# Softmax row sums in the attention phase: longer chains of elementwise adds before the ones-matmul, with the first diagonal step folded in

A Trainium2 kernel in Tile, reviewed for correctness before it was run.

## The reference

~~~python
import numpy as np
import jax
import jax.numpy as jnp
def _softmax(x, axis=-1):
    return jax.nn.softmax(x, axis=axis)
def _gelu(x):
    return jax.nn.gelu(x, approximate=True)
def _silu(x):
    return jax.nn.silu(x)
def _sigmoid(x):
    return jax.nn.sigmoid(x)
def _layernorm(x, axis=-1, eps=1e-05):
    m = jnp.mean(x, axis=axis, keepdims=True)
    v = jnp.var(x, axis=axis, keepdims=True)
    return (x - m) / jnp.sqrt(v + eps)
def _scatter_add(tgt, idx, src, axis=0):
    return tgt.at[idx].add(src)
def _segment_sum(src, seg, n):
    return jax.ops.segment_sum(src, seg, n)
kernel_name = 'mk_cond_seq_d1_seqx_r2_45b632'
def setup_inputs(seed: int=0):
    np.random.seed(seed)
    _w = jnp.asarray
    def _rec_inputs():
        import jax
        import jax.numpy as jnp
        _rk = jax.random.key(seed)
        x = -0.0002928 + 1 * jax.random.normal(jax.random.fold_in(_rk, 1), (2, 2048, 512), jnp.float32)
        _lenS = 2048 - jax.random.randint(jax.random.fold_in(_rk, 7), (2,), 0, max(1, 2048 // 4) + 1, jnp.int32)
        _lenS2 = 2048 - jax.random.randint(jax.random.fold_in(_rk, 8), (2,), 0, max(1, 2048 // 4) + 1, jnp.int32)
        cond_1024 = 0.0061147 + 1.02565 * jax.random.normal(jax.random.fold_in(_rk, 11), (2, 512), jnp.float32)
        return (x, cond_1024)
    x, cond_1024 = _rec_inputs()
    def _L0_cond_setup():
        import jax, jax.numpy as jnp
        import numpy as np
        D = 512
        H = 16
        HD = 4 * D
        B, T = (4, 512)
        EPS = 1e-05
        def _layernorm(x, g, b):
            mu = jnp.mean(x, axis=-1, keepdims=True)
            var = jnp.mean(jnp.square(x - mu), axis=-1, keepdims=True)
            return (x - mu) * jax.lax.rsqrt(var + EPS) * g + b
        def _attention(x, Wqkv, Wproj, bproj):
            b, t, c = x.shape
            hd = c // H
            qkv = (x @ Wqkv).reshape(b, t, 3, H, hd).transpose(2, 0, 3, 1, 4)
            q, k, v = (qkv[0], qkv[1], qkv[2])
            scale = hd ** (-0.5)
            scores = jnp.einsum('bhqd,bhkd->bhqk', q, k) * scale
            causal = jnp.tril(jnp.ones((t, t), bool))
            scores = jnp.where(causal, scores, -jnp.inf)
            attn = jax.nn.softmax(scores, axis=-1)
            out = jnp.einsum('bhqk,bhkd->bhqd', attn, v)
            out = out.transpose(0, 2, 1, 3).reshape(b, t, c)
            return out @ Wproj + bproj
        key = jax.random.key(seed)
        ks = jax.random.split(key, 12)
        s = 0.02
        return {'x': jax.random.normal(ks[0], (B, T, D), jnp.float32), 'condition': jax.random.normal(ks[1], (B, D), jnp.float32), 'Wqkv': jax.random.normal(ks[2], (D, 3 * D), jnp.float32) * s, 'Wproj': jax.random.normal(ks[3], (D, D), jnp.float32) * s, 'bproj': jnp.zeros((D,), jnp.float32), 'W1': jax.random.normal(ks[4], (D, HD), jnp.float32) * s, 'b1': jnp.zeros((HD,), jnp.float32), 'W2': jax.random.normal(ks[5], (HD, D), jnp.float32) * s, 'b2': jnp.zeros((D,), jnp.float32), 'g1': jnp.ones((D,), jnp.float32), 'be1': jnp.zeros((D,), jnp.float32), 'g2': jnp.ones((D,), jnp.float32), 'be2': jnp.zeros((D,), jnp.float32), 'Wada': jax.random.normal(ks[6], (D, 6 * D), jnp.float32) * s, 'bada': jax.random.normal(ks[7], (6 * D,), jnp.float32) * s}
    _L0_cond_all = _L0_cond_setup()
    _L0_cond_in = {k: v for k, v in _L0_cond_all.items() if k in ('Wqkv', 'Wproj', 'bproj', 'W1', 'b1', 'W2', 'b2', 'g1', 'be1', 'g2', 'be2', 'Wada', 'bada')}
    del _L0_cond_all
    return {'x': x, 'cond_1024': cond_1024, 'L0_cond_Wqkv': _L0_cond_in['Wqkv'], 'L0_cond_Wproj': _L0_cond_in['Wproj'], 'L0_cond_bproj': _L0_cond_in['bproj'], 'L0_cond_W1': _L0_cond_in['W1'], 'L0_cond_b1': _L0_cond_in['b1'], 'L0_cond_W2': _L0_cond_in['W2'], 'L0_cond_b2': _L0_cond_in['b2'], 'L0_cond_g1': _L0_cond_in['g1'], 'L0_cond_be1': _L0_cond_in['be1'], 'L0_cond_g2': _L0_cond_in['g2'], 'L0_cond_be2': _L0_cond_in['be2'], 'L0_cond_Wada': _L0_cond_in['Wada'], 'L0_cond_bada': _L0_cond_in['bada']}
def reference(x, cond_1024, L0_cond_Wqkv, L0_cond_Wproj, L0_cond_bproj, L0_cond_W1, L0_cond_b1, L0_cond_W2, L0_cond_b2, L0_cond_g1, L0_cond_be1, L0_cond_g2, L0_cond_be2, L0_cond_Wada, L0_cond_bada):
    import jax
    import jax.numpy as jnp
    def _L0_cond_ref(x, condition, Wqkv, Wproj, bproj, W1, b1, W2, b2, g1, be1, g2, be2, Wada, bada):
        import jax, jax.numpy as jnp
        import numpy as np
        D = 512
        H = 16
        HD = 4 * D
        B, T = (4, 512)
        EPS = 1e-05
        def _layernorm(x, g, b):
            mu = jnp.mean(x, axis=-1, keepdims=True)
            var = jnp.mean(jnp.square(x - mu), axis=-1, keepdims=True)
            return (x - mu) * jax.lax.rsqrt(var + EPS) * g + b
        def _attention(x, Wqkv, Wproj, bproj):
            b, t, c = x.shape
            hd = c // H
            qkv = (x @ Wqkv).reshape(b, t, 3, H, hd).transpose(2, 0, 3, 1, 4)
            q, k, v = (qkv[0], qkv[1], qkv[2])
            scale = hd ** (-0.5)
            scores = jnp.einsum('bhqd,bhkd->bhqk', q, k) * scale
            causal = jnp.tril(jnp.ones((t, t), bool))
            scores = jnp.where(causal, scores, -jnp.inf)
            attn = jax.nn.softmax(scores, axis=-1)
            out = jnp.einsum('bhqk,bhkd->bhqd', attn, v)
            out = out.transpose(0, 2, 1, 3).reshape(b, t, c)
            return out @ Wproj + bproj
        mod = jax.nn.silu(condition) @ Wada + bada
        sh_a, sc_a, gt_a, sh_m, sc_m, gt_m = jnp.split(mod, 6, axis=1)
        xn = _layernorm(x, g1, be1)
        xm = xn * (1.0 + sc_a[:, None, :]) + sh_a[:, None, :]
        x = x + gt_a[:, None, :] * _attention(xm, Wqkv, Wproj, bproj)
        xn = _layernorm(x, g2, be2)
        xm = xn * (1.0 + sc_m[:, None, :]) + sh_m[:, None, :]
        h = jax.nn.gelu(xm @ W1 + b1, approximate=False)
        x = x + gt_m[:, None, :] * (h @ W2 + b2)
        return x
    x = _L0_cond_ref(x, cond_1024, L0_cond_Wqkv, L0_cond_Wproj, L0_cond_bproj, L0_cond_W1, L0_cond_b1, L0_cond_W2, L0_cond_b2, L0_cond_g1, L0_cond_be1, L0_cond_g2, L0_cond_be2, L0_cond_Wada, L0_cond_bada)
    return x
_drawn_inputs = setup_inputs
def setup_inputs(seed=0):
    import zlib
    import numpy as np
    out = dict(_drawn_inputs(seed))
    spreads = {'L0_cond_bproj': (0.0, 0.29),
     'L0_cond_b1': (0.0, 0.536),
     'L0_cond_b2': (0.0, 0.315),
     'L0_cond_g1': (1.0, 0.6),
     'L0_cond_be1': (0.0, 0.8),
     'L0_cond_g2': (1.0, 0.6),
     'L0_cond_be2': (0.0, 0.8)}
    factors = {'L0_cond_Wqkv': 3.22, 'L0_cond_Wproj': 3.374, 'L0_cond_bada': 8.0}
    for name, (base, spread) in spreads.items():
        noise = np.random.default_rng([zlib.crc32(name.encode()), seed]).standard_normal(out[name].shape)
        drawn = base * np.exp(spread * noise) if base else spread * noise
        out[name] = jnp.asarray(drawn.astype(out[name].dtype))
    for name, factor in factors.items():
        out[name] = (out[name] * factor).astype(out[name].dtype)
    return out
~~~

## The kernel before

This version passed the check below.

Parts that the change does not touch are left out, as marked.

~~~python
from contextlib import ExitStack
import concourse.bass as bass
import concourse.tile as tile
from concourse import mybir
from concourse._compat import with_exitstack
from concourse.masks import make_causal_mask, make_identity
F32 = mybir.dt.float32
F32R = mybir.dt.float32r
BF16 = mybir.dt.bfloat16
AF = mybir.ActivationFunctionType
ALU = mybir.AluOpType
AX = mybir.AxisListType
PSUM = bass.MemoryType.PSUM
DRAM = bass.MemoryType.DRAM
P = 128
H = 16
HD = 32
EPS = 1e-5
QB = 512
MT = 512
MASKED = -1e30
@with_exitstack
# ... lines 23 to 41 left out
):
    nc = tc.nc
    B, T, D = x.shape
    HID = W1.shape[1]
    C = D // P
    FC = HID // P
    NT = T // P
    HC = P // HD
    TQ = QB // P
    NQ = T // QB
    MTT = MT // P
    NG = T // MT
    LAG = 2
    E_BUFS = 12
    EE_BUFS = 12
    AHEAD = 3
    const = ctx.enter_context(tc.tile_pool(name="const", bufs=1))
    dram = ctx.enter_context(tc.tile_pool(name="scratch", bufs=1, space=DRAM))
    def pool(name, bufs=1, **kw):
        return tc.tile_pool(name=name, bufs=bufs, reuse_waits="tile", **kw)
    bp_cm = pool("batch")
    bp = bp_cm.__enter__()
    ident = const.tile([P, P], F32, tag="ident", name="ident")
    make_identity(nc, ident)
    causal = bp.tile([P, QB], F32, tag="causal", name="causal")
    nc.gpsimd.memset(causal[:, : QB - P], 0.0)
    make_causal_mask(nc, causal[:, QB - P :], mask_val=MASKED)
    ones = bp.tile([P, P], F32, tag="ones", name="ones")
    nc.gpsimd.memset(ones, 1.0)
    eps = const.tile([P, 1], F32, tag="eps", name="eps")
    nc.gpsimd.memset(eps, EPS)
    sel = bp.tile([P, P], F32R, tag="sel", name="sel")
    nc.vector.tensor_scalar(sel, ones, -1.0, None, ALU.mult)
    tmask = bp.tile([P, TQ + 1], F32, tag="tmask", name="tmask")
    nc.vector.tensor_reduce(
        tmask[:, :TQ],
        ident.rearrange("p (h t l) -> p t h l", h=HC, l=2)[:, :TQ],
        axis=AX.XY,
        op=ALU.add,
    )
    nc.vector.tensor_copy(tmask[:, TQ:], tmask[:, TQ - 1 : TQ])
    fold, mhl = [], []
    for n in range(2):
        f = bp.tile([P, QB + P], F32R, tag=f"fold{n}", name=f"fold{n}")
        fold.append(f)
    for n in range(AHEAD + 1):
        m = bp.tile([P, HC, HD], F32R, tag=f"mhl{n}", name=f"mhl{n}")
        nc.vector.memset(m.bitcast(F32), 0.0)
        mhl.append(m)
    pickc = const.tile([P, 2, B], F32, tag="pickc", name="pickc")
    pick = const.tile([P, 2, B, P], F32, tag="pick", name="pick")
# ... lines 93 to 96 left out
    first_sqrt = const.tile([P, 1], F32, tag="first", name="first")
    nc.scalar.activation(first_sqrt, eps, AF.Sqrt)
    cols = const.tile([P, 64], F32, tag="cols", name="cols")
    mod = const.tile([P, 6, C, B], F32, tag="mod", name="mod")
    modr = const.tile([P, D], F32, tag="modr", name="modr")
    nc.gpsimd.memset(modr, 0.0)
    a1 = const.tile([P, C, B], F32, tag="a1", name="a1")
    c1 = const.tile([P, C, B], F32, tag="c1", name="c1")
    a2 = const.tile([P, C, B], F32, tag="a2", name="a2")
    c2 = const.tile([P, C, B], F32, tag="c2", name="c2")
    mv1 = const.tile([P, B * NT, 2], F32, tag="mv1", name="mv1")
    rstd1 = const.tile([P, B * NT], F32, tag="rstd1", name="rstd1")
    mv2 = const.tile([P, B * NT, 2], F32, tag="mv2", name="mv2")
    rstd2 = const.tile([P, B * NT], F32, tag="rstd2", name="rstd2")
    bgate = bp.tile([P, D], F32, tag="bgate", name="bgate")
# ... lines 112 to 117 left out
    qd = [
        [dram.tile([2, P, T], F32, tag=f"q{b}{c}", name=f"q{b}{c}") for c in range(C)]
        for b in range(B)
    ]
    kd = [
        [dram.tile([2, P, T], F32, tag=f"k{b}{c}", name=f"k{b}{c}") for c in range(C)]
# ... lines 124 to 126 left out
    sums_d, inv_d = [
        [dram.tile([C * NQ, HC, QB], F32, tag=f"{t}{b}", name=f"{t}{b}") for b in range(B)]
        for t in ("sum", "inv")
    ]
    wide_d = [
        [dram.tile([P, C, QB], F32, tag=f"wide{b}{i}", name=f"wide{b}{i}") for i in range(NQ)]
        for b in range(B)
    ]
    od = [
        [dram.tile([P, C, QB], F32, tag=f"o{b}{i}", name=f"o{b}{i}") for i in range(NQ)]
        for b in range(B)
    ]
    x1d = [
        dram.tile([P, D], F32, tag=f"x1d{n}", name=f"x1d{n}") for n in range(B * NT)
    ]
    w1d = [
        dram.tile([P, 7, C // 2, P], F32, tag=f"w1d{f}", name=f"w1d{f}")
        for f in range(FC // 2)
    ]
    w2d = dram.tile([P, FC // 2, 7, D // 2], F32, tag="w2d", name="w2d")
# ... lines 147 to 158 left out
    def stats(pool_, xt, n, mv, keep=False):
        st = pool_.tile([P, 6], F32, tag="stat", name="stat", bufs=2)
# ... lines 161 to 167 left out
    def rows_of(psum, r, b, tag):
        ps = psum.tile([P, D], F32, tag=tag, name="ps_rows")
        mm(ps, pick[:, r, b, :], modr, start=True, stop=True)
        return ps
    def transposed(pool_, psum, xts, n0, mv, rstd, a, c, b, dst):
        count = len(xts)
        per = 512 // (count * P)
        xns = []
        for t, xt in enumerate(xts):
            xn = pool_.tile([P, D], F32, tag="xn", name="xn", bufs=3)
# ... lines 178 to 180 left out
            )
            xns.append(xn)
        banks = []
        for cc in range(0, C, per):
            ps = psum.tile([P, per, count * P], F32, tag="mm", name="ps_xt")
            for ci in range(per):
                for t in range(count):
# ... lines 188 to 190 left out
                    )
            banks.append(ps)
        def modulate():
            for k in range(C):
                src = banks[k // per][:, k % per, :]
                if k % 2 == 0:
# ... lines 197 to 199 left out
                    )
                else:
                    nc.scalar.activation(
                        dst[:, k, :], src, AF.Identity,
                        bias=c[:, k, b : b + 1], scale=a[:, k, b : b + 1],
                    )
        return modulate
    units = []
    for c in range(C):
        order = range(NQ) if c == 0 else (0, 2, 1, 3)
        units += [(c, i) for i in order]
    last_order = [i for _, i in units[-NQ:]]
    def cost(w, masked):
        return w + 250 if masked else w + 190
    ps_s_cm = pool("ps_s", bufs=2, space=PSUM)
    ps_sp = ps_s_cm.__enter__()
    class Row:
        def __init__(self, b):
            self.b = b
            self.vv = bp.tile([P, NT, D], F32, tag="vv", name="vv")
            self.kst, self.qst, self.pools = {}, {}, {0: bp}
            self.at = 0
            self.todo = [
                (u, h, t, kb)
                for u, (_, i) in enumerate(units)
                for h in range(HC)
                for t in range(TQ)
                for kb in range(i + 1)
            ]
# ... lines 229 to 231 left out
        def load_keys(self, c, g, n=1):
            tok = slice(g * MT, (g + n) * MT)
            if g == 0:
                self.kst[c] = self.pools[c % 2].tile(
                    [P, HC, T], F32R, tag=f"kst{c % 2}", name="kst"
                )
            for r in range(4):
# ... lines 239 to 242 left out
        def load_queries(self, u):
            c, i = units[u]
            t = bp.tile([P, HC, QB], F32R, tag="qst", name="qst", bufs=AHEAD + 1)
            for r in range(4):
# ... lines 247 to 253 left out
        def load_sums(self, u0, u1):
            w = (u1 - u0) * HC * QB // P
            tag = "r" if u1 - u0 > 1 else "r1"
            self.r = bp.tile([P, w], F32, tag=tag, name="r")
            nc.sync.dma_start(self.r, self.flat(sums_d, u0, u1))
# ... lines 259 to 264 left out
        def widen(self, u, dst=None):
            c, i = units[u]
            dst = wide_d[self.b][i][:, c, :] if dst is None else dst
            nc.sync.dma_start(
                dst,
                inv_d[self.b][u].unsqueeze(1).to_broadcast([HC, HD, QB]),
            )
        def inverses(self, u, n):
# ... lines 273 to 275 left out
            if (k, n) == (0, 2):
                self.load_sums(0, n_early)
            elif (k, n) == (1, 2):
                self.invert(0, n_early)
                self.early = sorted(
                    range(n_early), key=lambda v: last_order.index(units[v][1])
                )
            elif k and (k > 1 or n > 2) and self.early:
                self.widen(self.early.pop(0))
            if k and n == 3:
                self.load_sums(u - 1, u)
            elif k and n == 6:
                self.invert(u - 1, u)
                self.widen(u - 1)
        def old_queries(self):
            t = bp.tile([P, HC, QB], F32R, tag="qst", name="qst", bufs=AHEAD + 1)
            return t.bitcast(F32)
        def prefetch(self):
            st = bp.tile([P, HC, T], F32R, tag="kst0", name="kst")
# ... lines 295 to 298 left out
            ]
            self.xt_s = [st[:, (2 * C + n) * QB : (2 * C + n + 1) * QB] for n in range(TQ)]
            self.wproj = st[:, 3 * C * QB :].rearrange("p (c d) -> p c d", c=C)
            t = self.old_queries()
            self.next_s = [t[:, n, :] for n in range(TQ)]
            b = self.b
            nc.sync.dma_start(self.wproj, Wproj.rearrange("(c p) f -> p c f", p=P))
            nc.sync.dma_start(bgate, bproj.partition_broadcast(P))
            nc.sync.dma_start(self.at_s[0], od[b][last_order[0]])
            for t in range(TQ):
                nc.sync.dma_start(self.xt_s[t], x_rows(b * NT + last_order[0] * TQ + t))
            for t in range(TQ):
                if b + 1 < B:
                    nc.sync.dma_start(self.next_s[t], x_rows((b + 1) * NT + t))
                else:
                    nc.sync.dma_start(self.next_s[t], x1d[t])
            nc.sync.dma_start(self.at_s[1], od[b][last_order[1]])
        def prepare(self, n):
            if n == 3:
                self.prefetch()
            elif n == 5:
                ps = rows_of(ps_sp, 0, self.b, "s")
                self.rb_s = [self.old_queries() for _ in range(2)]
# ... lines 322 to 333 left out
        def width(self, u, h, t, kb):
            last = kb == units[u][1]
            return ((t + 1) * P if last else QB), last
        def bank(self, u, h, t, kb, s):
            c, i = units[u]
            w, last = self.width(u, h, t, kb)
            mx = self.mx
            mm(
# ... lines 342 to 346 left out
            )
            m = mx[:, h * TQ + t, kb : kb + 1]
            if last:
                junk = bp.tile([P, QB], BF16, tag="junk", name="junk")
# ... lines 351 to 353 left out
                )
            else:
                nc.vector.tensor_reduce(m, s[:, :w], axis=AX.X, op=ALU.max)
            self.spent += cost(w, last)
        def split(self, u, mx, s):
            hl = mhl[u % (AHEAD + 1)][:, :, : 2 * TQ].rearrange(
                "p h (t l) -> p h t l", l=2
            )
            mx = mx.rearrange("p (h t) n -> p h t n", h=HC)
            m = s[:, : HC * TQ].rearrange("p (h t) -> p h t", h=HC)
            nc.vector.tensor_reduce(m, mx, axis=AX.X, op=ALU.max)
            nc.vector.tensor_reduce(hl[:, :, :, 0], mx, axis=AX.X, op=ALU.max)
# ... lines 366 to 376 left out
        def score(self, n, borrow=None):
            for k in range(n):
                if borrow and k % 2 == 0:
                    s = borrow()
                else:
                    s = ps_sp.tile([P, QB], F32, tag="s", name="s")
                item = self.todo.pop(0)
                u = item[0]
                if self.mx is None:
                    self.mx = bp.tile(
                        [P, HC * TQ, units[u][1] + 1], F32, tag="mx", name="mx", bufs=3
                    )
                self.bank(*item, s)
                if not self.todo or self.todo[0][0] != u:
                    self.split(u, self.mx, s)
                    self.mx = None
                    self.at += 1
        def rows(self, u):
            assert u < self.at and u == self.rows_made
            self.rows_made += 1
            ps = ps_sp.tile([P, P], F32, tag="s", name="ps_m")
# ... lines 398 to 400 left out
            nc.vector.tensor_tensor(
                fold[u % 2].rearrange("p (t q) -> p t q", t=TQ + 1),
                ps.unsqueeze(1).to_broadcast([P, TQ + 1, P]),
                tmask.unsqueeze(2).to_broadcast([P, TQ + 1, P]),
                ALU.mult,
            )
    cum, spent = [], 0
    for _, i in units:
        spent += HC * sum(
            cost(QB, False) * i + cost((t + 1) * P, True) for t in range(TQ)
        )
        cum.append(spent)
    def attention_phase(row):
        b, vv, kst, qst = row.b, row.vv, row.kst, row.qst
        with pool(f"att{b}") as ap, pool(
            f"ps_st{b}", bufs=HC, space=PSUM
        ) as ps_stp, pool(f"ps_o{b}", space=PSUM) as ps_op:
            row.pools[1] = ap
            n_bank = [0]
            def scores_t(u, step, n):
                def st_bank():
                    n_bank[0] += u == len(units) - 1
                    if n_bank[0] % 6 >= HC:
                        return ps_sp.tile([P, QB], F32, tag="s", name="st")
                    return ps_stp.tile([P, QB], F32, tag="st", name="st")
                c, i = units[u]
                tiles = steps_of[u][step]
                q0 = tiles[0][1]
                w = sum(QB - q for _, q in tiles)
                sts, es = [], []
                for h in range(HC):
                    g = slice(h * HD, (h + 1) * HD)
                    st = st_bank()
                    mm(
                        st[:, :w], sel[g, :], fold[u % 2][g, q0 : q0 + w],
                        start=True, stop=False,
                    )
                    sts.append(st)
                for h in range(HC):
                    at = 0
                    for j, q in tiles:
                        mm(
                            sts[h][:, at : at + QB - q],
                            kst[c][:, h, j * P : (j + 1) * P],
                            qst[u][:, h, q:],
                            start=False, stop=at + QB - q == w,
                        )
                        at += QB - q
                    e = ap.tile([P, QB], F32, tag="e", name="e", bufs=E_BUFS)
                    act(nc.scalar.activation(e[:, :w], sts[h][:, :w], AF.Exp))
                    if tiles[0][0] >= i * TQ:
                        d = e.rearrange("p (t k) -> p t k", k=P)[:, 0 : TQ : TQ - 1, :]
                        d = d[:, : len(tiles), :]
                        act(
                            nc.gpsimd.affine_select(
                                d, d, pattern=[[0, len(tiles)], [1, P]],
                                compare_op=ALU.is_ge, fill=0.0,
                                base=0, channel_multiplier=-1,
                            )
                        )
                    es.append(e)
                    if h < 2 and n >= 3 or h >= HC - n and n < 3:
                        row.score(1)
                if n >= 3:
                    row.score(1, st_bank)
                    row.score(min(n, HC) - 3)
                return es, max(0, n - HC)
            def new_sums():
                return [
                    ap.tile([P, QB], F32, tag="ee", name="ee", bufs=EE_BUFS)
                    for _ in range(HC)
                ]
            def add(u, h, dst, x, y):
                engine = nc.vector if u == len(units) - 1 else nc.gpsimd
                act(engine.tensor_tensor(dst, x, y, ALU.add))
            def pair_sums(u, es0, es1):
                out = new_sums()
                for h in range(HC):
                    add(u, h, out[h], es0[h], es1[h])
                return out
            def four_sums(u, ee0, ee1, heads):
                for h in heads:
                    add(u, h, ee0[h], ee0[h], ee1[h])
            def products(dst, lhs, es, q0, at, first, last):
                for h in range(HC):
                    mm(
                        dst[h * HD : (h + 1) * HD, q0:], lhs(h),
                        es[h][:, at : at + QB - q0], start=first, stop=last,
                    )
            def finish(u, o, sm):
                c, i = units[u]
                ot = ap.tile([P, QB], F32, tag="ot", name="ot", bufs=2)
                act(nc.scalar.copy(ot, o))
                sums = ap.tile([P, QB], F32, tag="sums", name="sums", bufs=2)
                act(nc.scalar.copy(sums, sm))
                nc.sync.dma_start(sums_d[b][u], sums[0:P:HD, :])
                nc.sync.dma_start(od[b][i][:, c, :], ot)
            pending = []
            now = 0
            def flush(upto):
                while pending and pending[0][0] <= upto:
                    pending.pop(0)[1]()
            steps_of = [
                [[(j, 0)] for j in range(i * TQ + 1)]
                + [[(i * TQ + 1, P), (i * TQ + 3, 3 * P)], [(i * TQ + 2, 2 * P)]]
                for _, i in units
            ]
            weight = []
            for u, (c, i) in enumerate(units):
                for n, tiles in enumerate(steps_of[u]):
                    w = sum(QB - q for _, q in tiles)
                    weight.append(1250 + (12 if n < i * TQ else 14) * w // 2)
            starts = [sum(len(s) for s in steps_of[:u]) for u in range(len(units) + 1)]
            def due(u, step):
                rate, past = 0.0, weight[step]
                for v in range(u + 1, len(units)):
                    left = sum(weight[step : max(step + 1, starts[v] - 3)])
                    rate = max(rate, (cum[v] - row.spent) / left)
                return row.spent + rate * past
            for u, (c, i) in enumerate(units):
                if NQ <= u + AHEAD < len(units):
                    row.load_queries(u + AHEAD)
                if u % NQ == 0 and c + 1 < C:
                    row.load_keys(c + 1, 0, NG)
                steps = len(steps_of[u])
                for n_step, tiles in enumerate(steps_of[u]):
                    last = n_step == steps - 1
                    if n_step == 0:
                        summed, later = set(), []
                        o = ps_op.tile([P, QB], F32, tag="o", name="o")
                        sm = ps_op.tile([P, QB], F32, tag="sm", name="sm")
                    ready = row.at
                    n = row.count(
                        due(u, starts[u] + n_step) - QB // 2, u + AHEAD - (n_step < 2)
                    )
                    es, rest = scores_t(u, n_step, n)
                    rest = len(row.todo) - rest
                    make_rows = False
                    if u + 1 < len(units) and row.rows_made == u + 1:
                        if last:
                            row.score(row.count(cum[-1], u + 1))
                        make_rows = last or (ready > u + 1 and n_step >= 1)
                    row.inverses(u, n_step)
                    if u == len(units) - 1:
                        row.prepare(n_step)
                    flush(now)
                    if make_rows:
                        row.rows(u + 1)
                    row.score(max(0, len(row.todo) - rest))
                    def tile_by_tile(dst, lhs, es, tiles, first, last):
                        at = 0
                        for n, (j, q) in enumerate(tiles):
                            products(
                                dst, lambda h: lhs(j, h), es, q, at,
                                first and n == 0, last and n == len(tiles) - 1,
                            )
                            at += QB - q
                    def values(es=es, tiles=tiles, c=c, o=o, first=n_step == 0, last=last):
                        tile_by_tile(
                            o,
                            lambda j, h: vv[:, j, (c * HC + h) * HD : (c * HC + h + 1) * HD],
                            es, tiles, first, last,
                        )
                    def row_sums(es, last, tiles=((0, 0),), sm=sm, summed=summed):
                        first = not summed
                        summed.add(len(summed))
                        tile_by_tile(sm, lambda j, h: ones[:, :HD], es, tiles, first, last)
                    if later:
                        four_sums(u, *later.pop(0))
                    pending.append((now + LAG, values))
                    if n_step >= i * TQ:
                        pending.append(
                            (
                                now + LAG,
                                lambda f=row_sums, es=es, tiles=tiles, last=last: f(
                                    es, last, tiles
                                ),
                            )
                        )
                    elif n_step % 2 == 0:
                        even = es
                    else:
                        ee = pair_sums(u, even, es)
                        if n_step % 4 == 1:
                            ee0 = ee
                        else:
                            end = n_step + 1 == i * TQ
                            for heads in ([(0, 1), (2, 3)] if end else [range(HC)]):
                                later.append((ee0, ee, heads))
                            pending.append(
                                (
                                    now + LAG + 2 + end,
                                    lambda f=row_sums, ee=ee0: f(ee, False),
                                )
                            )
                    if last:
                        pending.append((now + LAG, lambda u=u, o=o, sm=sm: finish(u, o, sm)))
                    pending.sort(key=lambda p: p[0])
                    now += 1
            flush(now + LAG)
    class Qkv:
        def __init__(self, row, qp, psum):
            self.row, self.qp, self.psum = row, qp, psum
            self.xts, self.xmT = {}, {}
            self.w = qp.tile([P, C, 3 * D], F32, tag="wqkv", name="wqkv")
        def load_x(self, g):
            xts = []
            for t in range(MTT):
                xt = self.qp.tile([P, D], F32, tag="x", name="x", bufs=4)
                nc.sync.dma_start(xt, x_rows(self.row.b * NT + g * MTT + t))
                xts.append(xt)
            self.xts[g] = xts
        def load_w(self, queue):
            w_v = Wqkv.rearrange("(c p) f -> p c f", p=P)
            for f in range(0, 3 * D, D):
                act(queue.dma_start(self.w[:, :, f : f + D], w_v[:, :, f : f + D]))
        def stats(self, g, t, keep=False):
            n0 = self.row.b * NT + g * MTT
            stats(self.qp, self.xts[g][t], n0 + t, mv1, keep)
            if t == MTT - 1:
                inv_std(mv1, rstd1, n0, n0 + MTT)
        def norm(self, g, j):
            b = self.row.b
            if j == 0:
# ... lines 625 to 627 left out
                self.xmT[g] = self.qp.tile([P, C, MT], F32, tag="xmT", name="xmT", bufs=2)
# ... lines 629 to 633 left out
        def group(self, g, hp, between, among):
# ... lines 635 to 638 left out
            for f in range(C):
                for which in range(2):
                    ps = psum.tile([P, MT], F32, tag="mm", name="ps_qk")
# ... lines 642 to 648 left out
                    hl = hp.tile([P, 2, MT], F32R, tag="hl", name="hl", bufs=2)
                    scale = HD**-0.5 if which == 0 else 1.0
                    nc.scalar.activation(hl[:, 0, :], ps, AF.Copy, scale=scale)
                    nc.vector.scalar_tensor_tensor(
                        hl[:, 1, :], ps, scale, hl[:, 0, :].bitcast(F32),
                        ALU.mult, ALU.subtract,
                    )
                    dst = (qd if which == 0 else kd)[b][f]
                    nc.sync.dma_start(
                        dst[:, :, tok].rearrange("l p t -> p l t"), hl.bitcast(F32)
# ... lines 659 to 664 left out
            for t in range(MTT):
                ps = psum.tile([P, D], F32, tag="mm", name="ps_v")
# ... lines 667 to 675 left out
        def run(self, hp, also):
            row = self.row
            for g in range(NG):
                def between(n):
                    if g + 1 < NG:
                        if n == 0 and g + 1 not in self.xts:
                            self.load_x(g + 1)
                        if n in (5, 8):
                            self.norm(g + 1, n // 8)()
                    also(g, n)
                def among(n, k):
                    if g > 0 and n >= 2:
                        past = 4 * (n - 2) + k + 1
                        if g == 1:
                            row.score(row.count(cum[0] * past / 40, 0))
                        else:
                            past += 40 * (g - 2)
                            row.score(
                                row.count(
                                    cum[0] + (cum[2] - cum[0]) * past / 80,
                                    1 if g == 2 and n < 7 else 2,
                                )
                            )
# ... lines 699 to 703 left out
    class Quarters:
# ... lines 705 to 722 left out
        def store(self):
            while self.to:
                dst, w = self.to.pop()
                nc.gpsimd.dma_start(dst, w)
        def step(self):
            self.store()
            f, self.at = self.at, self.at + 1
            if f >= FC:
                return
            if not self.rooms:
                self.rooms = self.more_rooms()
            w = self.rooms.pop(0).rearrange("p (n c d) -> p n c d", n=7, d=P)
            for n, src in zip((2, 1, 6, 5), self.quarters(f)):
                nc.gpsimd.dma_start(w[:, n], src)
# ... lines 737 to 744 left out
            if f < FC // 2:
                self.to.append((w1d[f], w))
            else:
                self.to.append(
                    (w2d[:, f - FC // 2], w.rearrange("p n c d -> p n (c d)"))
                )
    def project_phase(row, psum, between):
        b = row.b
        with pool(f"proj{b}") as pp:
            n = 0
            ats = list(row.at_s)
            rbs = {1: row.rb_s[1], 2: row.old_queries(), 3: row.rb_s[0]}
            rows_x = [b * NT + i * TQ + t for i in last_order for t in range(TQ)]
            xts = list(row.xt_s)
            def tokens(upto):
                while len(xts) < min(upto, NT):
                    xt = pp.tile([P, D], F32, tag="xt", name="xt", bufs=6)
                    nc.sync.dma_start(xt, x_rows(rows_x[len(xts)]))
                    xts.append(xt)
            row.load_sums(len(units) - 1, len(units))
            tokens(TQ + 6)
            for k, i in enumerate(last_order):
                if k in (0, 1):
                    at = pp.tile([P, C, QB], F32, tag="at", name="at", bufs=2)
                    nc.sync.dma_start(at, od[b][last_order[k + 2]])
                    ats.append(at)
                at = ats[k]
                for t in range(TQ):
                    if n == 0:
# ... lines 774 to 776 left out
                        )
                    elif n == 3:
                        row.invert(len(units) - 1, len(units))
                    elif n == 4:
                        row.widen(len(units) - 1, rbs[3][:, C - 1, :])
                    tokens(n + 6)
                    nt, xt = rows_x[n], xts[n]
                    act(nc.gpsimd.tensor_tensor(xt, xt, bgate, ALU.add))
                    ps = psum.tile([P, D], F32, tag="mm", name="ps_o")
# ... lines 786 to 804 left out
    ) as ps_mm:
        rows = wp.tile([n_rows, P], F32, tag="rows", name="rows")
# ... lines 807 to 818 left out
        def load_wada(s0, s1):
            w = wp.tile([P, 2, C, D], F32, tag="wada", name="wada")
            if s0 % 3 == 2:
                mr = modr
            else:
                mr = wp.tile([P, D], F32, tag="mr", name="mr")
# ... lines 825 to 838 left out
        ps_c = ps_mm.tile([P, n_rows], F32, tag="mm", name="ps_c")
        transpose(ps_c, rows)
        nc.vector.tensor_copy(cols[:, :n_rows], ps_c)
        sc = wp.tile([P, C, HD], F32, tag="sc", name="sc")
        nc.vector.memset(sc, 0.0)
        def modulation(s0):
            w, mr = wada.pop(s0)
            ps = ps_sp.tile([P, D], F32, tag="s", name="ps_mod")
            for k in range(C // 2):
# ... lines 848 to 858 left out
            ps_t = ps_sp.tile([P, C, 2, B], F32, tag="s", name="ps_modt")
# ... lines 860 to 886 left out
        def also(g, n):
            if g == NG - 1 and n % 2 == 0:
                quarters.step()
            if g == 0 and n == 2:
                load_wada(2, 5)
            elif g == 1 and n == 3:
                modulation(2)
                load_wada(3, 4)
            elif g == 2 and n == 3:
                modulation(3)
                scale_shift(a2, c2, r_g2, r_be2, 3, 4)
        quarters = Quarters()
        with pool("hl0") as hp:
            def rooms():
                w = wp.tile([P, 2 * C * D], F32, tag="wada", name="w7")
# ... lines 902 to 907 left out
    with pool("qkv1") as qp, pool("ps_qkv1", bufs=6, space=PSUM) as ps_mm:
# ... lines 909 to 925 left out
        with pool("hl1") as hp:
            quarters.more_rooms = lambda: [
                hp.tile([P, piece], F32, tag="w7", name="w7", bufs=2)
# ... lines 929 to 934 left out
    NM = B * T // (2 * MT)
    HF = FC // 2
    HK = C // 2
    with ExitStack() as mlp:
# ... lines 939 to 941 left out
        xm = wp.tile([P, C, 2, MT], F32, tag="xm", name="xm")
        sx = wp.tile([P, 5, HK, MT], F32, tag="sx", name="sx")
# ... lines 944 to 961 left out
        def load_w1(f):
            w = wp.tile([P, HF * 2 * P], F32, tag="w7", name="w7", bufs=2)
# ... lines 964 to 966 left out
        def load_w2(n):
            w = wp.tile([P, HF * 2 * P], F32, tag="w7", name="w7", bufs=2)
# ... lines 969 to 971 left out
        gb = wp.tile([P, C, B], F32, tag="gb", name="gb")
        gbias = wp.tile([P, C, B], F32, tag="gbias", name="gbias")
        def gate_columns():
            ps = ps_op.tile([P, C, B], F32, tag="o", name="ps_g")
# ... lines 976 to 1003 left out
        def spare():
            return mp.tile([P, MT], F32, tag="c", name="c", bufs=8)
# ... lines 1006 to 1009 left out
        def hidden(f, w, h):
            def product(n, x):
                ps = ps_mm.tile([P, MT], F32, tag="mm", name="ps_h")
# ... lines 1013 to 1038 left out
        def tail(m, h, yt, w2s, between, among):
            b = m * 2 * MT // T
            yt += [
                [
                    mp.tile([P, MT], F32, tag="yt", name="yt", bufs=2 * C)
# ... lines 1044 to 1049 left out
            def products(n, operand, each):
                w = w2s.pop(0)
                xs = [operand(f) for f in range(HF)]
                for dd in range(HK):
                    ps = ps_mm.tile([P, MT], F32, tag="mm", name="ps_y")
# ... lines 1055 to 1062 left out
                if n + 2 < 7:
                    w2s.append(load_w2(ORDER[n + 2]))
                else:
                    w7.append(load_w1(n + 2 - 7))
            def summed(x, y, op):
                tiles = []
                for f in range(0, HF, 2):
                    t = mp.tile([P, 2, MT], F32, tag="sh", name="sh", bufs=5)
# ... lines 1071 to 1074 left out
                    nc.vector.tensor_tensor(t, a, b_, op)
                    tiles.append(t)
                return lambda f: tiles[f // 2][:, f % 2, :]
            def done(chunk, g):
                nc.scalar.activation(
# ... lines 1080 to 1106 left out
            b11, b12, b21, b22 = (0, 0), (1, 0), (0, 1), (1, 1)
            products(0, lambda f: hid(0, 0, f), p2)
            products(1, lambda f: hid(1, 1, f), p5)
            products(2, summed(b21, b11, ALU.subtract), p4)
            products(3, summed(b12, b22, ALU.subtract), p3)
# ... lines 1112 to 1114 left out
        ORDER = (4, 3, 1, 2, 0, 5, 6)
        def residual(m, g, tag):
            xts = []
            for t in range(MTT):
                xt = mp.tile([P, D], F32, tag=tag, name=tag, bufs=MTT)
                nc.sync.dma_start(xt, x1d[(2 * m + g) * MTT + t])
                xts.append(xt)
            return xts
        def rows_out(m, yt, g, xts, parts, last):
            for t in range(MTT):
                ps = ps_op.tile([P, D], F32, tag="o", name="ps_o")
                for lo, hi in parts:
                    for k in range(lo, hi):
                        transpose(
# ... lines 1129 to 1131 left out
                    nc.vector.tensor_tensor(xts[t][:, d], ps[:, d], xts[t][:, d], ALU.add)
                if last:
                    n = (2 * m + g) * MTT + t
                    t0 = (n % NT) * P
                    nc.sync.dma_start(out[n // NT, t0 : t0 + P, :], xts[t])
        ready = None
        for m in range(NM):
            h = [
                [
                    mp.tile([P, 4, MT], F32, tag="h4", name="h4", bufs=2 * FC // 4)
# ... lines 1142 to 1146 left out
            for f in range(HF):
                hidden(f, w7.pop(0), h)
                if f + 2 < HF:
                    w7.append(load_w1(f + 2))
                else:
                    w2s.append(load_w2(ORDER[f + 2 - HF]))
                if ready and f in (1, 2):
# ... lines 1154 to 1157 left out
            if m + 1 < NM:
                def load_pair(n):
                    xts = []
                    for k in range(2):
                        x1 = mp.tile([P, D], F32, tag="x1", name="x1", bufs=4)
# ... lines 1163 to 1188 left out
_INS = [
# ... lines 1190 to 1193 left out
_OUTS = [((2, 2048, 512), "float32")]
def kernel(**inputs):
# ... lines 1196 to 1202 left out
    for name in _INS:
        a = _np.ascontiguousarray(inputs[name])
        arrays[f"in_{name}_dram"] = a
        args.append(
            nc.dram_tensor(
# ... lines 1208 to 1210 left out
    for i, (shape, dtype) in enumerate(_OUTS):
        dt = _mybir.dt.from_np(_np.dtype(dtype))
        args.append(nc.dram_tensor(f"out_{i}_dram", shape, dt, kind="ExternalOutput").ap())
# ... lines 1214 to 1218 left out
~~~

## The change

The change moves softmax-denominator work from TensorE to GpSimd. In every unit with off-diagonal key blocks, except the last unit, pair sums of exponentials are added into a running `chain` of two, four or three pairs, according to the query block. The full-width diagonal step also joins the final chain, so one ones-matmul per head replaces several. The narrower diagonal steps keep their own row sums, with the first of them delayed so that the full-width chain opens the accumulation.

~~~diff
--- before.py
+++ after.py
@@ -477,9 +477,9 @@
                 out = new_sums()
                 for h in range(HC):
                     add(u, h, out[h], es0[h], es1[h])
                 return out
-            def four_sums(u, ee0, ee1, heads):
+            def add_to(u, ee0, ee1, heads):
                 for h in heads:
                     add(u, h, ee0[h], ee0[h], ee1[h])
             def products(dst, lhs, es, q0, at, first, last):
                 for h in range(HC):
@@ -526,8 +526,10 @@
                 for n_step, tiles in enumerate(steps_of[u]):
                     last = n_step == steps - 1
                     if n_step == 0:
                         summed, later = set(), []
+                        chained = 0 < i and u < len(units) - 1
+                        chain_of = {2: 4, 3: 3}.get(i, 2) if chained else 2
                         o = ps_op.tile([P, QB], F32, tag="o", name="o")
                         sm = ps_op.tile([P, QB], F32, tag="sm", name="sm")
                     ready = row.at
                     n = row.count(
@@ -565,14 +567,16 @@
                         first = not summed
                         summed.add(len(summed))
                         tile_by_tile(sm, lambda j, h: ones[:, :HD], es, tiles, first, last)
                     if later:
-                        four_sums(u, *later.pop(0))
+                        add_to(u, *later.pop(0))
                     pending.append((now + LAG, values))
-                    if n_step >= i * TQ:
+                    if n_step == i * TQ and chained:
+                        later.append((chain, es, range(HC)))
+                    elif n_step >= i * TQ:
                         pending.append(
                             (
-                                now + LAG,
+                                now + LAG + (chained and not last),
                                 lambda f=row_sums, es=es, tiles=tiles, last=last: f(
                                     es, last, tiles
                                 ),
                             )
@@ -580,20 +584,25 @@
                     elif n_step % 2 == 0:
                         even = es
                     else:
                         ee = pair_sums(u, even, es)
-                        if n_step % 4 == 1:
-                            ee0 = ee
+                        k = n_step // 2 % chain_of
+                        if k == 0:
+                            chain = ee
                         else:
                             end = n_step + 1 == i * TQ
-                            for heads in ([(0, 1), (2, 3)] if end else [range(HC)]):
-                                later.append((ee0, ee, heads))
-                            pending.append(
-                                (
-                                    now + LAG + 2 + end,
-                                    lambda f=row_sums, ee=ee0: f(ee, False),
+                            parts = [range(HC)]
+                            if end and not chained:
+                                parts = [(0, 1), (2, 3)]
+                            for heads in parts:
+                                later.append((chain, ee, heads))
+                            if k == chain_of - 1:
+                                pending.append(
+                                    (
+                                        now + LAG + 2 + end,
+                                        lambda f=row_sums, ee=chain: f(ee, False),
+                                    )
                                 )
-                            )
                     if last:
                         pending.append((now + LAG, lambda u=u, o=o, sm=sm: finish(u, o, sm)))
                     pending.sort(key=lambda p: p[0])
                     now += 1
~~~

## The check

The check is the build for the chip, then a run in the instruction-level simulator with its race detector on. The run must end, and the outputs must be finite and agree with the reference within bounds. The ways it can end:

A. it passes
B. a data race: two accesses to the same memory (SBUF, PSUM or DRAM) that nothing orders, a PSUM bank conflict among them
C. a semaphore race: a wait that different increments can meet, or an increment or clear that is not ordered with a wait and can change what the wait sees
D. deadlock or hang: instructions wait on each other for ever, whether the build finds the cycle, the simulator stops, or the run times out
E. NaN or inf turns up in an output or on the way
F. wrong values: finite, but they differ from the reference by more than the check allows
G. a read of memory that was never written or still holds another tile's data, or an access out of bounds
H. the build refuses the kernel: no space, an operand or instruction that the hardware rules do not allow, or a check of the builder such as low-precision accumulation
I. the chip stops the program with an error

## The review, before the run

Sizes: HC=4, TQ=4, NQ=4 and 16 units. A unit with query block `i` has 4i+3 steps. Let D = i*TQ be the diagonal step. D+1 is the combined narrow step, D+2 is the last step, and D+3 and D+4 are steps 0 and 1 of the next unit.

**Chain coverage, safe.** `k = n_step // 2 % chain_of` gives these chains:
- i=1: pairs 0,1.
- i=2: pairs 0..3.
- i=3: pairs 0,1,2 twice.

Each chain closes exactly, and the last one closes at D-1. Unit 15 and the i=0 units keep the old sequence, since `chain_of` 2 equals the old `n_step % 4` test.

**Adds before the matmul, safe.** The final pair enters `later` at D-1 and is added at D. The diagonal `es` is appended after that pop and added at D+1. The chain's row sum is due at (D-1)+2+2+1 = D+4. The first i=3 chain is added at 4 and 6 and read at 9. `later` is empty before each reset.

**PSUM start and stop, safe.** For i=1 the first row sum must cover all 512 columns. The narrow D+1 sum now runs at D+1+2+1 = D+4, together with the chain. The stable sort keeps append order: chain, D+1 sum, D+2 values, D+2 sum with `last`, `finish`. `first = not summed` is evaluated at execution, so `start` falls on the full-width chain. `finish` reads after the stop. The new unit first writes `o` and `sm` at D+5 or later.

**Operands, safe.** The diagonal step has `tiles=[(i*TQ, 0)]`, so all 512 columns of `e` are written, and the triangle is zeroed by `affine_select` before the add. Both operands are fp32 in SBUF, so GpSimd never touches PSUM, which it cannot access (the Trainium skill, "PSUM — Partial Sum Buffer"). Closures bind `ee=chain`, `sm` and `summed` by default argument.

**`ee` slots, safe.** Twelve slots are three sets. The peak in code order is two: the running chain with either one temporary set or one chain awaiting its matmul. Each flush that releases a chain precedes that step's `pair_sums`.

**`e` slots, the least trusted place.** `E_BUFS = 12` is three steps of four tiles. Previously every reader of set n was emitted by step n+2, before set n+3 was written. Now `now + LAG + (chained and not last)` puts the D+1 row sum in the flush of D+4. The exponentials of D+4 need those same slots and are emitted earlier, in `scores_t`.

The exp of D+4 therefore waits for a matmul that comes later in the code. That matmul needs only the chain, `sm` and old `e` tiles, none of which depend on D+4. The four score matmuls ahead of it need `st` banks freed by D+3, which is also fine.

The danger is `row.score(1, st_bank)`. It takes a fifth `st` tile when n >= 3, and its bank is freed only by an exp of D+4. Score cost over step weight is about 0.65, so n is roughly (0.65*4322-256)/702, between 3 and 4. The borrow is therefore likely at that step.

If the helper `mm`, whose body is not shown, pins TensorE to code order, this closes a cycle: exp, D+1 row sum, borrowed score, exp. If TensorE work may be reordered when ready, the row sum overtakes the blocked score and the cost is a stall. The visible code wraps ScalarE, GpSimd and some other instructions in `act(...)`; no visible line pins matmuls. ScalarE and GpSimd order adds no cycle, because the row sum's inputs all come earlier on both.

**Races and numerics, safe.** All tiles are Tile-managed, so read and write hazards, including the in-place chain add, are ordered. Only the fp32 summation order changes.

The slot squeeze is real, but it resolves if matmuls can pass a blocked one, which is the likelier reading.

Chances: A 57%, B 1%, C 1%, D 33%, E 1%, F 3%, G 2%, H 2%, I 0%.

Forecast: A

## The result

The version deadlocked.

~~~text
DeadlockException: Deadlock detected!
Tile kst_3104 (needed by I-3105, InstDMACopy from kernel.py::239) is waiting for a slot of tag 'kst0' of pool 'batch' (bufs=1); all of that tag's slots are held by kst_340.
Tile e_1897 (needed by I-1898, InstActivation from kernel.py::450) is waiting for a slot of tag 'e' (without tag= or offset=, a tile's tag is its name) of pool 'att0' (bufs=12); all of that tag's slots are held by e_1757, e_1765, e_1774, e_1779, e_1808, e_1816, e_1823, e_1827, e_1853, e_1859, e_1866, e_1869.
Tile st_1915 (needed by I-1916, InstMatmult from kernel.py::153) is waiting for a slot of tag 'st' (without tag= or offset=, a tile's tag is its name) of pool 'ps_st0' (bufs=4); all of that tag's slots are held by st_1888, st_1890, st_1892, st_1894.
Tile qst_2384 (needed by I-2385, InstDMACopy from kernel.py::247) is waiting for a slot of tag 'qst' (without tag= or offset=, a tile's tag is its name) of pool 'batch' (bufs=4); all of that tag's slots are held by qst_1107, qst_1496, qst_1837, qst_775.
Tile kst_4885 (needed by I-4886, InstDMACopy from kernel.py::239) is waiting for a slot of tag 'kst1' of pool 'att0' (bufs=1); all of that tag's slots are held by kst_1392.
If the tiles on a line above must be live at the same time, raise bufs= for their tag or give some of them another tag.
  line 1223, in kernel: with _tile.TileContext(nc) as tc:
~~~

## The repair

A later version passed the same check. Against the failing version:

~~~diff
--- before.py
+++ after.py
@@ -46,20 +46,20 @@
     C = D // P
     FC = HID // P
     NT = T // P
     HC = P // HD
     TQ = QB // P
     NQ = T // QB
     MTT = MT // P
     NG = T // MT
     LAG = 2
-    E_BUFS = 12
-    EE_BUFS = 12
+    E_BUFS = 16
+    EE_BUFS = 8
     AHEAD = 3
     const = ctx.enter_context(tc.tile_pool(name="const", bufs=1))
     dram = ctx.enter_context(tc.tile_pool(name="scratch", bufs=1, space=DRAM))
     def pool(name, bufs=1, **kw):
         return tc.tile_pool(name=name, bufs=bufs, reuse_waits="tile", **kw)
     bp_cm = pool("batch")
     bp = bp_cm.__enter__()
     ident = const.tile([P, P], F32, tag="ident", name="ident")
     make_identity(nc, ident)
@@ -467,26 +467,26 @@
                 return es, max(0, n - HC)
             def new_sums():
                 return [
                     ap.tile([P, QB], F32, tag="ee", name="ee", bufs=EE_BUFS)
                     for _ in range(HC)
                 ]
             def add(u, h, dst, x, y):
                 engine = nc.vector if u == len(units) - 1 else nc.gpsimd
                 act(engine.tensor_tensor(dst, x, y, ALU.add))
-            def pair_sums(u, es0, es1):
-                out = new_sums()
+            def add_to(u, chain, es):
                 for h in range(HC):
-                    add(u, h, out[h], es0[h], es1[h])
-                return out
-            def add_to(u, ee0, ee1, heads):
-                for h in heads:
-                    add(u, h, ee0[h], ee0[h], ee1[h])
+                    add(u, h, chain[h], chain[h], es[h])
+            def begin_chain(u, es0, es1):
+                chain = new_sums()
+                for h in range(HC):
+                    add(u, h, chain[h], es0[h], es1[h])
+                return chain
             def products(dst, lhs, es, q0, at, first, last):
                 for h in range(HC):
                     mm(
                         dst[h * HD : (h + 1) * HD, q0:], lhs(h),
                         es[h][:, at : at + QB - q0], start=first, stop=last,
                     )
             def finish(u, o, sm):
                 c, i = units[u]
                 ot = ap.tile([P, QB], F32, tag="ot", name="ot", bufs=2)
@@ -520,21 +520,20 @@
             for u, (c, i) in enumerate(units):
                 if NQ <= u + AHEAD < len(units):
                     row.load_queries(u + AHEAD)
                 if u % NQ == 0 and c + 1 < C:
                     row.load_keys(c + 1, 0, NG)
                 steps = len(steps_of[u])
                 for n_step, tiles in enumerate(steps_of[u]):
                     last = n_step == steps - 1
                     if n_step == 0:
-                        summed, later = set(), []
-                        chained = 0 < i and u < len(units) - 1
-                        chain_of = {2: 4, 3: 3}.get(i, 2) if chained else 2
+                        summed = set()
+                        in_chain = {2: 2 * TQ, 3: 6}.get(i, TQ)
                         o = ps_op.tile([P, QB], F32, tag="o", name="o")
                         sm = ps_op.tile([P, QB], F32, tag="sm", name="sm")
                     ready = row.at
                     n = row.count(
                         due(u, starts[u] + n_step) - QB // 2, u + AHEAD - (n_step < 2)
                     )
                     es, rest = scores_t(u, n_step, n)
                     rest = len(row.todo) - rest
                     make_rows = False
@@ -561,53 +560,39 @@
                         tile_by_tile(
                             o,
                             lambda j, h: vv[:, j, (c * HC + h) * HD : (c * HC + h + 1) * HD],
                             es, tiles, first, last,
                         )
                     def row_sums(es, last, tiles=((0, 0),), sm=sm, summed=summed):
                         first = not summed
                         summed.add(len(summed))
                         tile_by_tile(sm, lambda j, h: ones[:, :HD], es, tiles, first, last)
-                    if later:
-                        add_to(u, *later.pop(0))
                     pending.append((now + LAG, values))
-                    if n_step == i * TQ and chained:
-                        later.append((chain, es, range(HC)))
-                    elif n_step >= i * TQ:
+                    sums_of, wait = None, 0
+                    if n_step < i * TQ:
+                        k = n_step % in_chain
+                        if k == 0:
+                            even = es
+                        elif k == 1:
+                            chain = begin_chain(u, even, es)
+                        else:
+                            add_to(u, chain, es)
+                        if k == in_chain - 1 and n_step + 1 < i * TQ:
+                            sums_of, wait = (chain, False), 2
+                    elif i and n_step == i * TQ:
+                        add_to(u, chain, es)
+                        sums_of, wait = (chain, False), 2
+                    else:
+                        sums_of, wait = (es, last, tiles), i > 0 and not last
+                    if sums_of:
                         pending.append(
-                            (
-                                now + LAG + (chained and not last),
-                                lambda f=row_sums, es=es, tiles=tiles, last=last: f(
-                                    es, last, tiles
-                                ),
-                            )
+                            (now + LAG + wait, lambda f=row_sums, s=sums_of: f(*s))
                         )
-                    elif n_step % 2 == 0:
-                        even = es
-                    else:
-                        ee = pair_sums(u, even, es)
-                        k = n_step // 2 % chain_of
-                        if k == 0:
-                            chain = ee
-                        else:
-                            end = n_step + 1 == i * TQ
-                            parts = [range(HC)]
-                            if end and not chained:
-                                parts = [(0, 1), (2, 3)]
-                            for heads in parts:
-                                later.append((chain, ee, heads))
-                            if k == chain_of - 1:
-                                pending.append(
-                                    (
-                                        now + LAG + 2 + end,
-                                        lambda f=row_sums, ee=chain: f(ee, False),
-                                    )
-                                )
                     if last:
                         pending.append((now + LAG, lambda u=u, o=o, sm=sm: finish(u, o, sm)))
                     pending.sort(key=lambda p: p[0])
                     now += 1
             flush(now + LAG)
     class Qkv:
         def __init__(self, row, qp, psum):
             self.row, self.qp, self.psum = row, qp, psum
             self.xts, self.xmT = {}, {}
~~~

## Which parts matter

Each of these was run through the same check:

- only the part of the repair at lines 55 to 56 (from `E_BUFS = 12`) of the failing version: passed the check

## Why

The fault is the extra step of delay on the narrow diagonal row sum, `now + LAG + (chained and not last)`, with `E_BUFS = 12`. Each step writes four `e` tiles, so the tag holds three steps.

The message shows where it stuck:
- kst_1392 has tag `kst1` in pool `att0`, so it was loaded at u=0. The next query tiles, qst_1496 and qst_1837, come from `load_queries` at u=1 and u=2. qst_1837 lies between e_1827 and e_1853.
- Unit 0 has three steps (`now` 0 to 2) and unit 1 has seven (3 to 9). Unit 2 starts at `now` = 10.
- e_1774 to e_1779 differ by 5: exp, select, two score matmuls, tile. That is the two-tile step, `now` = 8.
- e_1823 to e_1827 differ by 4: exp, select, one matmul, tile. That is `now` = 9.
- e_1866 to e_1869 differ by 3, with no select: unit 2, step 0, `now` = 10.
- e_1897 therefore belongs to `now` = 11. The extra 3 or 4 in the earlier gaps are scores after h=0 and h=1, so n >= 3 in those steps. With one score of each size at `now` = 11, the last exp is 1914 and the borrowed bank is 1915, as printed.

Code order is as follows:
1. The set of e_1757 is written at `now` = 8. Its row sum is queued for 8 + 2 + 1 = 11.
2. At `now` = 11, `scores_t` takes st_1888 to st_1894. It then needs e_1897 for I-1898, and all 12 slots are taken.
3. Still inside `scores_t`, `row.score(1, st_bank)` needs st_1915 for I-1916. All four banks wait for the exps of step 2.
4. Only afterwards does `flush(now)` emit the row sum that last reads the e_1757 set.

So I-1898 waits for the row sum of step 4. I-1916 waits for I-1898 or one of its siblings. The row sum stands behind I-1916 on TensorE.

That last edge is inferred, because the body of `mm` is left out. The row sum's inputs all come from earlier code, and the message lists no `sm` or `ee` slot. TensorE order is what remains to hold it. Before the change the sum was due at `now` = 10, ahead of the exps of `now` = 11.

The kst and qst lines concern later loads. They wait for tiles whose readers are stuck behind this cycle.

In the repair, `E_BUFS = 16` and `EE_BUFS = 8` passed alone. With four sets, the exps of `now` = 11 take the fourth set and free their banks. I-1916 and then the row sum run. The e_1757 slots are next needed at `now` = 12, after that flush. This is a cure, because every reader of a set now precedes in code the step that reuses its slots.

The message points to `E_BUFS`, since no `ee` slot is waited for. Lowering `EE_BUFS` frees nothing in the cycle; it keeps the two tags together at 24 tiles. Two `ee` sets suffice, as the run shows. `E_BUFS = 16` with `EE_BUFS = 12` was not run.

The rest of the repair (`begin_chain`, the new `add_to`, `in_chain`, `sums_of`) rewrites the chain and has no part in the cure. It keeps the delay as `i > 0 and not last`, so with 12 slots it should still deadlock (not run).

Dropping the delay alone was not run. For i=1 and i=2 the narrow sum would then run before the full-width chain and would carry `start` without covering columns 0 to 127, so the result would rest on the written-bits of PSUM.

## On a chip

The build stops at slot allocation, so this version never reaches a chip. If the same order were issued with the same slot waits, it would hang: the Trainium skill's "TensorE: Matmul & The Clock Gate" says matmuls start and complete in program order, so a row sum could not pass the blocked score matmul.

## The review in hindsight

The review found the whole cycle: the D+1 sum emitted in the flush of D+4, the three sets of `e`, the fifth `st` tile, and n between 3 and 4. It then chose another letter and gave D 33%.

The step that went wrong is "it resolves if matmuls can pass a blocked one, which is the likelier reading." The ground given was "no visible line pins matmuls", but the body of `mm` was left out, so its absence from view proved nothing either way.

The visible code leaned the other way. Every matmul shown goes through `mm`, just as the ScalarE and GpSimd work of `attention_phase` goes through `act`. `LAG`, `pending` and `flush` place matmuls by hand, which has little purpose if TensorE work is reordered freely.

The old counts were also exact: each reader of a set was emitted by step n+2 and the set was reused at n+3. The review stated that rule and saw it broken. A slot whose release now comes later in code than its waiter should have decided the forecast until free reordering was shown.

## What to carry to other kernels

When a change delays the last reader of a pooled tile by a step, recount the slots: check that the reader comes in code order before the step that reuses them, and if it does not, raise `bufs`. Here the delay went from n+2 to n+3, and 16 slots in place of 12, one more step's worth of tiles, passed. Then look between waiter and releaser for another allocation on the releasing engine, such as a borrowed PSUM bank, because that is what closed the cycle. Do not count on the releasing instruction overtaking a blocked one unless the code shows that it may.
